# A change to a kernel

A Trainium2 kernel in raw Bass. Each change is traced through the code before it is run; then its result is given, and at the end why.

## The inputs

From the reference program:

~~~python
kernel_name = 'mk_early_fusion_embed_d1_tok_img512_r4_fb93b4'
~~~

The reference program's inputs, by name, type and shape:

~~~text
x: float32 [16, 1, 128, 128]
x_txt: int32 [16, 77]
mask_BS_f1_0: float32 [16, 77]
L0_tok_W1_w: float32 [128, 256]
L0_tok_W1_b: float32 [128]
L0_tok_W1_sw: float32 [128, 256]
L0_tok_W1_sb: float32 [128]
L0_tok_W2_w: float32 [128, 256]
L0_tok_W2_b: float32 [128]
L0_tok_W2_sw: float32 [128, 256]
L0_tok_W2_sb: float32 [128]
L0_tok_W3_w: float32 [128, 128]
L0_tok_W3_b: float32 [128]
L0_tok_eps_in1: float32 [256]
L0_tok_eps_out1: float32 [128]
L0_tok_eps_in2: float32 [256]
L0_tok_eps_out2: float32 [128]
L0_txt_item_emb: float32 [100001, 128]
L0_txt_pos_emb: float32 [200, 128]
L0_txt_Wq: float32 [4, 128, 128]
L0_txt_bq: float32 [4, 128]
L0_txt_Wk: float32 [4, 128, 128]
L0_txt_bk: float32 [4, 128]
L0_txt_Wv: float32 [4, 128, 128]
L0_txt_bv: float32 [4, 128]
L0_txt_Wo: float32 [4, 128, 128]
L0_txt_bo: float32 [4, 128]
L0_txt_ln1_g: float32 [4, 128]
L0_txt_ln1_b: float32 [4, 128]
L0_txt_ln2_g: float32 [4, 128]
L0_txt_ln2_b: float32 [4, 128]
L0_txt_W1: float32 [4, 128, 512]
L0_txt_b1: float32 [4, 512]
L0_txt_W2: float32 [4, 512, 128]
L0_txt_b2: float32 [4, 128]
L0_txt_lnf_g: float32 [128]
L0_txt_lnf_b: float32 [128]
L0_attn_w_qkv: float32 [384, 128]
L0_attn_b_qkv: float32 [384]
L0_attn_w_u: float32 [128, 128]
L0_attn_b_u: float32 [128]
L0_attn_w_out: float32 [128, 128]
L0_attn_b_out: float32 [128]
L0_ffn_gate_w: float32 [16, 128]
L0_ffn_expert_bias: float32 [16]
L0_ffn_shared_gate_up: float32 [256, 128]
L0_ffn_shared_down: float32 [128, 128]
L0_ffn_expert_gate_up: float32 [16, 256, 128]
L0_ffn_expert_down: float32 [16, 128, 128]
~~~

## The kernel

This version passes the check below. Parts that the changes do not touch are left out, as marked.

~~~python
from contextlib import ExitStack
import numpy as np
import concourse.bass as bass
from concourse import mybir
F32 = mybir.dt.float32
F32R = mybir.dt.float32r
BF16 = mybir.dt.bfloat16
I32 = mybir.dt.int32
U32 = mybir.dt.uint32
ALU = mybir.AluOpType
ACT = mybir.ActivationFunctionType
AX = mybir.AxisListType
P = 128
D = 128
B = 16
NH, HD = 8, 16
VW = HD + 1
LAYERS = 4
S_IMG, S_TXT = 64, 77
S_ALL = S_IMG + S_TXT
K_JOINT = S_ALL // 2 + 1
IMG_TILES = B * S_IMG // P
TXT_TOKENS = B * S_TXT
TXT_TILES = -(-TXT_TOKENS // P)
TILES = IMG_TILES + TXT_TILES
LAST_ROWS = TXT_TOKENS - (TXT_TILES - 1) * P
COLS = TILES * P
T0 = IMG_TILES * P
FF = 4
E = 16
CHUNK_TILES = 3
CHUNK = CHUNK_TILES * P
# ... lines 33 to 38 left out
EXP_CAP = 30.0
IMG_GROUPS = [(0, 4), (4, 4)]
TXT_GROUPS = [(8, 4), (12, 3), (15, 3)]
ALL_GROUPS = IMG_GROUPS + TXT_GROUPS
NG = len(TXT_GROUPS)
NI = len(IMG_GROUPS)
NA = len(ALL_GROUPS)
OUT_GROUPS = [(0, 4), (8, 4), (4, 2), (12, 3), (6, 2), (15, 3)]
NO = len(OUT_GROUPS)
# ... lines 48 to 59 stand in the diff
HIDDEN_BANKS, W2_BANKS = (2, 3, 5, 6, 7), (4, 1, 0)
C_ID, C_CAUSAL, C_JOINT, C_MASKL, C_HEAD, C_POS = 0, 128, 205, 276, 353, 361
C_IOTA = 489
C_ALL = 505
# ... lines 64 to 68 left out
JR_BV, JR_BO, JR_W3B, JR_FG, JR_FB, JR_EB = 0, 128, 256, 384, 512, 640
JR_ALL = 656
class Unit:
# ... lines 72 to 77 stand in the diff
    def __call__(self, k):
        return self.l * B + k
    def group(self, g):
        return self.l * (B // 4) + g
    def values(self):
        return self.l * 4 + 4
def build(nc, a, out):
    ctx = ExitStack()
    with ctx:
        def sb(name, shape, dt=F32):
            return ctx.enter_context(nc.sbuf_tensor(name, shape, dt))
        def sem(name):
            return ctx.enter_context(nc.semaphore(name))
        const = sb("const", [P, C_ALL])
# ... lines 92 to 99 left out
        eps_t = sb("eps_t", [P, TILES])
        half_t = sb("half_t", [P, TILES])
        x_tok = sb("x_tok", [P, TILES, D])
        x_norm = sb("x_norm", [P, TILES, D])
# ... lines 104 to 107 left out
        ctxT = sb("ctxT", [P, COLS])
# ... lines 109 to 124 left out
        jrow = sb("jrow", [P, JR_ALL])
# ... lines 126 to 139 left out
        with ExitStack() as early:
            def sbe(name, shape, dt=F32):
                return early.enter_context(nc.sbuf_tensor(name, shape, dt))
            v_txt = sbe("v_txt", [P, B, NH, VW])
            gelu_t = sbe("gelu_t", [P, 2, FF, 512])
# ... lines 145 to 150 left out
            patches = sbe("patches", [P, 2, T0])
            tok_w = sbe("tok_w", [P, 2, 2, D])
            tok_sw = sbe("tok_sw", [P, 2, 2, D])
            tok_w3 = sbe("tok_w3", [P, D])
            tok_b = sbe("tok_b", [P, 4])
            noise = sbe("noise", [P, 6 + 2 * D])
            noise_abs = sbe("noise_abs", [P, 6 + 2 * D])
# ... lines 158 to 163 stand in the diff
        w_lo = sb("w_lo", [P, E + 1, EW], F32R)
        h_hi = sb("h_hi", [P, COLS], F32R)
        h_lo = sb("h_lo", [P, COLS], F32R)
        hg_hi = sb("hg_hi", [P, 2, CHUNK], F32R)
        hg_lo = sb("hg_lo", [P, 2, CHUNK], F32R)
        gates = sb("gates", [P, TILES, 2 * E], F32R)
        ps = ctx.enter_context(nc.psum_tensor("ps", [P, 8, 512], F32))
        s_const = sem("s_const")
        s_tokin = sem("s_tokin")
# ... lines 173 to 179 stand in the diff
        whi_sb = sem("whi_sb")
        wlo_sb = sem("wlo_sb")
# ... lines 182 to 187 left out
        s_zero = sem("s_zero")
        s_masks = sem("s_masks")
        s_dve = sem("s_dve")
        s_act = sem("s_act")
# ... lines 192 to 202 stand in the diff
        ln_eps = sem("ln_eps")
        ln_rstd = sem("ln_rstd")
        xn_ready = sem("xn_ready")
# ... lines 206 to 229 left out
        txt_done = sem("txt_done")
# ... lines 231 to 247 left out
        def text_units():
            return [Unit(S_TXT, S_TXT, T0 + b * S_TXT, kview(b % 2, S_TXT), v_txt[:, b],
                         mask_l_bf[0:PAD_ROW + 1, :], txt_mask[0:PAD_ROW + 1, b, :],
                         (b % 4) * S_TXT, b) for b in range(B)]
# ... lines 252 to 321 left out
        def attend_act(act, units, at, evict_ctx, beside=lambda i: None):
            n = len(units)
            for i in range(n + 3):
                if 0 <= i - 1 < n:
                    u, j = units[i - 1], i - 1
                    act.wait_ge(pTb_psum, at(j + 1))
                    if j >= 2:
                        act.wait_ge(o_psum, at(j - 1))
                    nc.scalar.activation(probsT[0:u.nk, j % 2, 1, 0:4 * u.nq], ps[0:u.nk, 5, 0:4 * u.nq],
                                         ACT.Copy).then_inc(pTb_sb, 1)
                if i < n:
                    u = units[i]
                    act.wait_ge(shifted_sb, at(i + 1))
                    nc.scalar.activation(probs[0:u.nq, i % 2, :, 0:4 * u.nk], probs[0:u.nq, i % 2, :, 0:4 * u.nk],
                                         ACT.Exp).then_inc(probs_sb, 1)
                if 0 <= i - 3 < n and (i - 3) % 4 == 3:
                    act.wait_ge(c_psum, at(i - 2))
                    evict_ctx((i - 3) // 4)
                beside(i)
# ... lines 341 to 386 left out
        def tile_stats(t0, nt):
            for t in range(t0, t0 + nt):
                last = nc.vector.bn_stats(stats[:, t, :], x_tok[:, t, :])
            return last
        def norm_moments(dve, group, n):
            t0, nt = group
            dve.wait_ge(ln_stats, n)
            nc.vector.memset(wait_carrier[:], 0.0)
            for t in range(t0, t0 + nt):
                last = nc.vector.bn_aggr(mv[:, t, :], stats[:, t, :])
            last.then_inc(ln_mv, 1)
        def norm_apply(dve, group, n):
            t0, nt = group
            dve.wait_ge(ln_rstd, n)
            for t in range(t0, t0 + nt):
                last = nc.vector.tensor_scalar(x_norm[:, t, :], x_tok[:, t, :], mv[:, t, 0:1],
                                               rstd[:, t:t + 1], ALU.subtract, ALU.mult)
            last.then_inc(xn_ready, 1)
        def norm_root(pool, group, n):
            s = slice(group[0], group[0] + group[1])
            pool.wait_ge(ln_mv, n)
            nc.gpsimd.tensor_tensor(veps[:, s], mv[:, s, 1], eps_t[:, s], ALU.add).then_inc(ln_eps, 1)
            pool.wait_ge(ln_eps, n)
            nc.gpsimd.tensor_tensor(rstd[:, s], veps[:, s], half_t[:, s], ALU.pow).then_inc(ln_rstd, 1)
        def norm_transpose(pe, group, n, bank):
            t0, nt = group
            pe.wait_ge(xn_ready, n)
            for t in range(t0, t0 + nt):
                last = nc.tensor.transpose(ps[:, bank, (t - t0) * P:(t - t0 + 1) * P], x_norm[:, t, :], ident)
            last.then_inc(xT_psum, 1)
        def group_cols(group):
            return slice(group[0] * P, (group[0] + group[1]) * P)
        def bank_cols(bank, group, col=0):
            return ps[:, bank, col:col + group[1] * P].rearrange("p (t d) -> p t d", t=group[1])
        def project_tokens(weights, src, t0, nt, b, col=0):
            for t in range(t0, t0 + nt):
                last = nc.tensor.matmul(ps[:, b, col + (t - t0) * P:col + (t - t0 + 1) * P], src[:, t * P:(t + 1) * P],
                                        weights, start=True, stop=True)
            return last
        def row_of(r, n, rows=P):
            return r[0:rows].unsqueeze(1).broadcast_to([rows, n, r.shape[1]])
# ... lines 428 to 446 stand in the diff
            sp.dma_start(x_norm[:, IMG_TILES:TILES - 1, :],
                         a["pos"][0:n9, :].rearrange("(t p) d -> p t d", p=P)).then_inc(s_pos, 16)
            sp.dma_start(x_norm[0:LAST_ROWS, TILES - 1, :], a["pos"][n9:TXT_TOKENS, :]).then_inc(s_pos, 16)
# ... lines 450 to 455 stand in the diff
            with sp.Fori(1, LAYERS) as l:
                lo = l * P
                sp.wait_ge(v_psum, l * 4)
                sp.dma_start(w_qkv_t[:], a["w_qkv"][bass.ds(lo, P), :]).then_inc(s_wqkv, 16)
                sp.wait_ge(wo_psum, l * TXT_ADDS)
                sp.dma_start(w_o_t[:], a["w_o"][bass.ds(lo, P), :]).then_inc(s_wo, 16)
                sp.wait_ge(w1_psum, l * (NG * FF))
                sp.dma_start(w_1_t[:], a["w_1"][bass.ds(lo, P), :]).then_inc(s_w1, 16)
                sp.wait_ge(gelu_sb, l * (NG * FF))
                sp.dma_start(vec[:], a["vec"][bass.ds(lo, P), :]).then_inc(s_vec, 16)
                sp.wait_ge(bias_added, l * (1 + NG))
                sp.dma_start(row[:], a["row"][bass.ds(l, 1), :].broadcast_to([P, 3 * D])).then_inc(s_row, 16)
# ... lines 468 to 470 left out
            sp.wait_ge(w2_psum, LAYERS * NG)
            sp.wait_ge(bias_added, LAYERS * (1 + NG))
# ... lines 473 to 478 left out
            with sp.Fori(0, CHUNKS) as c:
                sp.wait_ge(final_sb, c + 2)
                sp.dma_start(out[bass.ds(c * CHUNK, CHUNK), :].rearrange("(t p) d -> p t d", p=P),
                             x_tok[:, bass.ds(c * CHUNK_TILES, CHUNK_TILES), :]).then_inc(s_out, 16)
            sp.wait_ge(s_out, 16 * CHUNKS)
        @block.gpsimd
        def _(pool):
            nc.gpsimd.memset(x_tok[:, TILES - 1, :], 0.0).then_inc(s_zero, 1)
            pool.wait_ge(s_idx, 32)
            pool.wait_ge(s_zero, 1)
            for t in range(TXT_TILES):
                rows = P if t < TXT_TILES - 1 else LAST_ROWS
# ... lines 491 to 506 stand in the diff
                        pool.wait_ge(k_sb, l * NG + {0: 1, 7: 2, 13: NG}[b])
# ... lines 508 to 510 left out
                    else:
# ... lines 512 to 531 stand in the diff
                                        row_of(jrow[:, JR_FG:JR_FG + D], nt), ALU.mult).then_inc(gained, 1)
# ... lines 533 to 542 stand in the diff
                if b >= 2:
# ... lines 544 to 550 stand in the diff
                if b in (11, 15):
                    for g in ((0, 1) if b == 11 else (2, 3)):
                        s = group_cols(OUT_GROUPS[g])
                        pool.wait_ge(silu_ctx, g + 1)
                        nc.gpsimd.tensor_tensor(uT[:, s], uT[:, s], hT[:, s], ALU.mult).then_inc(gated_sb, 1)
                for e in range(max(b - 2, 0), b - 1 if b < B - 1 else E + 1):
                    pool.wait_ge(whi_sb, e + 1)
# ... lines 558 to 564 stand in the diff
                nc.gpsimd.tensor_tensor(h_lo[:, s], hT[:, s], h_hi[:, s].bitcast(F32),
                                        ALU.subtract).then_inc(hlo_sb, 1)
            n = 2 * (E + 1)
            with pool.Fori(0, CHUNKS // 2) as c:
                for p in range(n):
# ... lines 570 to 572 left out
                    nc.gpsimd.tensor_tensor(hg_lo[:, p % 2, :], hg_t[:, p % 2, :], hg_hi[:, p % 2, :].bitcast(F32),
# ... lines 574 to 579 stand in the diff
            act.wait_ge(s_tokin, 16 * 7)
            nc.scalar.activation(noise_abs[:], noise[:], ACT.Abs).then_inc(s_act, 1)
# ... lines 582 to 591 stand in the diff
                                     ACT.Copy).then_inc(ctxT_sb, 1)
            def joint_ctx(g):
                wi, wt = 2 * S_IMG, 2 * S_TXT
                nc.scalar.activation(ctxT[:, g * wi:(g + 1) * wi], ps[:, 7, 0:wi], ACT.Copy)
                nc.scalar.activation(ctxT[:, T0 + g * wt:T0 + (g + 1) * wt], ps[:, 7, wi:wi + wt],
                                     ACT.Copy).then_inc(ctxT_sb, 1)
            def norm_out(group, n, bank, gain=None, shift=None):
                act.wait_ge(xT_psum, n)
                dst, src = hT[:, group_cols(group)], ps[:, bank, 0:group[1] * P]
                if gain is None:
                    ins = nc.scalar.activation(dst, src, ACT.Copy)
                else:
                    ins = nc.scalar.activation(dst, src, ACT.Identity, bias=shift, scale=gain)
                ins.then_inc(hT_sb, 1)
            with act.Fori(0, LAYERS) as l:
                act.wait_ge(s_vec, l * 16 + 16)
                for what, g in QK_ORDER:
# ... lines 609 to 611 left out
                    else:
                        act.wait_ge(k_psum, l * NG + (g + 1))
# ... lines 614 to 620 stand in the diff
                    if what == "T":
                        norm_out(TXT_GROUPS[f], l * (2 * NG) + (NG + f + 1), T2_BANKS[f],
# ... lines 623 to 628 left out
                    nt = TXT_GROUPS[g][1]
                    nc.scalar.activation(gelu_t[:, g % 2, f, 0:nt * P], ps[:, HIDDEN_BANKS[j % 5], 0:nt * P],
# ... lines 631 to 638 stand in the diff
                act.wait_ge(u_psum, g + 1)
                nc.scalar.activation(uT[:, group_cols(group)], ps[:, 7, 0:group[1] * P], ACT.Identity,
                                     bias=jvec[:, JV_BU:JV_BU + 1]).then_inc(u_sb, 1)
            def silu_context(groups, ctx_groups):
                act.wait_ge(ctxT_sb, LAYERS * 4 + ctx_groups)
                for group in groups:
                    s = group_cols(group)
                    nc.scalar.activation(hT[:, s], ctxT[:, s], ACT.Silu).then_inc(silu_ctx, 1)
# ... lines 647 to 673 left out
            with act.Fori(0, CHUNKS // 2) as c:
                for p in range(n + 4):
# ... lines 676 to 687 left out
                    if p >= 3 and (p - 3) % (E + 1) == E:
# ... lines 689 to 691 left out
                            act.wait_ge(oT_psum, c * 2 + 1)
# ... lines 693 to 719 stand in the diff
                    nc.tensor.matmul(ps[:, Q_BANKS[g], 0:nt * P], w_qkv_t[:, 0:D], rhs,
# ... lines 721 to 735 left out
                    last.then_inc(v_psum, 1)
# ... lines 737 to 755 stand in the diff
                            pe.wait_ge(s_w2, l * 16 + 16)
# ... lines 757 to 763 left out
                    else:
                        (t0, nt), j = TXT_GROUPS[what], what * FF + f
                        pe.wait_ge(hT_sb, l * (2 * NG) + (NG + what + 1))
                        if j >= 5:
                            pe.wait_ge(gelu_sb, l * (NG * FF) + (j - 4))
# ... lines 769 to 780 stand in the diff
                    if g >= 1:
                        before = 0 if m == 3 else LAYERS * NG
# ... lines 783 to 794 left out
            pe.wait_ge(q_sb, LAYERS * NG + NA)
            pe.wait_ge(k_sb, LAYERS * NG + NA)
            pe.wait_ge(u_sb, NA)
            pe.wait_ge(v_sb, LAYERS * 4 + 4)
            def added_joint(i):
                pe.wait_ge(x_joint, 1 + list(ALL_SPARE).index(i))
            def project_joint(i):
                t0, nt, ctx_groups = ALL_SPARE[i]
                pe.wait_ge(gated_sb, 2 if ctx_groups == 4 else 4)
                project_tokens(jw[:, 4 * D:5 * D], uT, t0, nt, 6, SPARE_COL).then_inc(wo_psum, 1)
            attend_pe(pe, joint_units(), Passed(LAYERS), lambda k: LAYERS * B + k, ALL_SPARE, project_joint,
                      added_joint)
            def logits(groups):
                for t0, nt in groups:
                    for t in range(t0, t0 + nt):
                        last = nc.tensor.matmul(ps[:, 6, t * E:(t + 1) * E], hT[:, t * P:(t + 1) * P], w_gate[:],
# ... lines 811 to 829 stand in the diff
            for g, (t0, nt) in enumerate(ALL_GROUPS):
# ... lines 831 to 834 left out
            pe.wait_ge(gT_sb, NA)
# ... lines 836 to 842 left out
            with pe.Fori(0, CHUNKS // 2) as c:
                for p in range(n + 4):
                    k, e = divmod(p, E + 1)
                    if p < n:
                        tok = bass.ds(c * (2 * CHUNK) + k * CHUNK, CHUNK)
# ... lines 848 to 876 left out
        def _(dve):
            chain = [0]
            def link(ins):
                chain[0] += 1
                ins.then_inc(s_dve, 1)
                dve.wait_ge(s_dve, chain[0])
            dve.wait_ge(s_const, 16)
# ... lines 884 to 893 left out
            nc.vector.tensor_scalar(
                v_txt[0:S_TXT, :, :, HD], pad_col1[0:S_TXT, :].unsqueeze(2).broadcast_to([S_TXT, B, NH]),
                1.0, None, ALU.add)
# ... lines 897 to 902 stand in the diff
            for m in range(2):
                for h in range(2):
                    nc.vector.scalar_tensor_tensor(
                        tok_sw[:, m, h, :], tok_sw[:, m, h, :], noise[:, 2 * m + h:2 * m + h + 1],
                        noise[:, 6 + m * D:6 + (m + 1) * D], ALU.mult, ALU.mult)
                last = nc.vector.scalar_tensor_tensor(tok_bn[:, m:m + 1], tok_b[:, 2 * m + 1:2 * m + 2],
# ... lines 909 to 955 stand in the diff
                for g, group in enumerate(TXT_GROUPS):
# ... lines 957 to 960 left out
                for j in range(4):
                    dve.wait_ge(v_psum, l * 4 + (j + 1))
                    nc.vector.tensor_tensor(
                        v_txt[0:S_TXT, 4 * j:4 * j + 4, :, 0:HD],
                        ps[0:S_TXT, V_BANKS[j], :].rearrange("p (b h w) -> p b h w", b=4, w=HD),
# ... lines 966 to 973 stand in the diff
                        if k == 0:
                            dve.wait_ge(bias_added, l * (1 + NG) + 1)
# ... lines 976 to 982 stand in the diff
                        norm_apply(dve, TXT_GROUPS[0], second_norm(1))
                    if i == 17:
                        norm_moments(dve, TXT_GROUPS[1], second_norm(2))
                attend_dve(dve, text_units(), lambda k: l * B + k, text_beside)
                t0, nt = TXT_GROUPS[2]
# ... lines 988 to 994 stand in the diff
                for g, (t0, nt) in enumerate(TXT_GROUPS):
                    dve.wait_ge(bias_added, l * (1 + NG) + (g + 2))
# ... lines 997 to 1003 stand in the diff
                norm_apply(dve, TXT_GROUPS[NG - 1], second_norm(2 * NG))
            def joint_q(g):
                group = ALL_GROUPS[g]
                dve.wait_ge(q_psum, LAYERS * NG + g + 1)
# ... lines 1008 to 1027 stand in the diff
                    v_joint[0:K_JOINT, 4 * j:4 * j + 4, :, 0:HD],
# ... lines 1029 to 1035 stand in the diff
                    t0, nt, _ = ALL_SPARE[i]
                    if k == 0:
                        dve.wait_ge(bias_added, LAYERS * (1 + NG) + 1)
                    dve.wait_ge(wo_psum, LAYERS * TXT_ADDS + k + 1)
                    nc.vector.tensor_tensor(x_tok[:, t0:t0 + nt, :], x_tok[:, t0:t0 + nt, :],
                                            bank_cols(6, (t0, nt), SPARE_COL), ALU.add).then_inc(x_joint, 1)
                    dve.wait_ge(x_joint, k + 1)
                    last = tile_stats(t0, nt)
                    if i in (23, 25, 30, 32):
                        last.then_inc(ln_stats, 1)
# ... lines 1046 to 1093 left out
            with dve.Fori(0, CHUNKS // 2) as c:
                for p in range(n + 4):
                    if p < n:
# ... lines 1097 to 1101 left out
                        ins = nc.vector.tensor_tensor((hg_t if shared else su_t)[:, p % 2, :], silu_t[:, p % 2, :],
# ... lines 1103 to 1199 left out
~~~

## The check

Each version is built for the chip and then run in the instruction-level simulator with its race detector on. The run must end, and the outputs must be finite and agree with the reference within bounds. A version can fail by a data race, a semaphore race, a deadlock, NaN or inf, wrong values, a read of memory that it has not written, or a refusal by the build. The simulator fills memory that was never written with NaN and refuses most reads of bytes that still belong to an earlier tile.

## Change 1, to the kernel above

~~~diff
--- before.py
+++ after.py
@@ -48,12 +48,16 @@
 OUT_EARLY = 4
 TXT_SPARE = {11: (8, 2, 2), 12: (10, 2, 2), 15: (12, 2, 3), 16: (14, 1, 3)}
 ALL_SPARE = {22: (0, 2, 4), 23: (2, 2, 4), 24: (8, 2, 4), 25: (10, 2, 4), 30: (4, 2, 6), 31: (12, 2, 6), 32: (14, 1, 6)}
+TOK_STEPS = {3: 0, 4: 1, 10: 2}
+TOK_TILES = IMG_TILES // LAYERS
 TXT_ADDS = len(TXT_SPARE) + 1
 ADDS = TXT_ADDS + NG
 SPARE_COL = NH * VW
 QK_ORDER = [("T", 0), ("T", 1), ("QK", 0), ("T", 2), ("QK", 1), ("QK", 2)]
 FFN_ORDER = ([("T", 0), (0, 0), (0, 1), ("T", 1), (0, 2), (0, 3), (1, 0), (1, 1), ("T", 2), (1, 2), (1, 3), ("W", 0)]
              + [(2, f) for f in range(FF)] + [("W", 1), ("W", 2)])
+JOINT_ORDER = [("T", 0), ("T", 1), ("QKU", 0), ("T", 2), ("QKU", 1), ("T", 3), ("QKU", 2), ("T", 4), ("QKU", 3),
+               ("QKU", 4)]
 Q_BANKS, K_BANKS, V_BANKS = (6, 4, 0), (7, 1, 2), (6, 7, 4, 5)
 T1_BANKS, T2_BANKS = (2, 3, 5), (0, 1, 0)
 OUT_BANKS = (0, 1, 2, 3, 5, 7)
@@ -72,6 +76,8 @@
     def __init__(self, nq, nk, qcol, kslot, vals, mask_l, mask_r, c_off, kexp_no):
         self.nq, self.nk, self.qcol, self.kslot, self.vals = nq, nk, qcol, kslot, vals
         self.mask_l, self.mask_r, self.c_off, self.kexp_no = mask_l, mask_r, c_off, kexp_no
+def norm_no(l, k):
+    return l * (2 * NG + 1) + k
 class Passed:
     def __init__(self, l):
         self.l = l
@@ -158,6 +164,17 @@
             noise_root = sbe("noise_root", [P, 6 + 2 * D])
             noise_sign = sbe("noise_sign", [P, 6 + 2 * D])
             tok_bn = sbe("tok_bn", [P, 2])
+            gate_t = sbe("gate_t", [P, TOK_TILES * P])
+            inner_t = sbe("inner_t", [P, TOK_TILES * P])
+            cap_t = sbe("cap_t", [P, TOK_TILES * P])
+            exp_t = sbe("exp_t", [P, TOK_TILES * P])
+            ratio_t = sbe("ratio_t", [P, TOK_TILES * P])
+            mid_t = sbe("mid_t", [P, TOK_TILES * P])
+            img_t = sbe("img_t", [P, TOK_TILES, D])
+            img_stats = sbe("img_stats", [P, TOK_TILES, 6])
+            img_mv = sbe("img_mv", [P, TOK_TILES, 2])
+            img_veps = sbe("img_veps", [P, TOK_TILES])
+            img_rstd = sbe("img_rstd", [P, TOK_TILES])
             pos_b = sbe("pos_b", [P, D])
         w_stage = sb("w_stage", [P, STAGE, EW])
         w_hi = sb("w_hi", [P, E + 1, EW], F32R)
@@ -173,7 +190,7 @@
         s_idx = sem("s_idx")
         s_txtin = sem("s_txtin")
         s_pos = sem("s_pos")
-        s_gather = sem("s_gather")
+        s_gather = [sem(f"s_gather{g}") for g in range(NG)]
         s_joint = sem("s_joint")
         s_gate = sem("s_gate")
         s_expert = [sem(f"s_expert{k}") for k in range(STAGE)]
@@ -192,11 +209,16 @@
         noise_ready = sem("noise_ready")
         tokw_ready = sem("tokw_ready")
         tok_psum = sem("tok_psum")
-        tok_min = sem("tok_min")
+        tok_taken = sem("tok_taken")
+        tok_cap = sem("tok_cap")
         tok_exp = sem("tok_exp")
+        tok_num = sem("tok_num")
+        tok_den = sem("tok_den")
+        tok_rec = sem("tok_rec")
+        tok_part = sem("tok_part")
         tok_mid = sem("tok_mid")
-        tok_out = sem("tok_out")
-        img_ready = sem("img_ready")
+        img_stat = sem("img_stat")
+        embedded = sem("embedded")
         x_upd = sem("x_upd")
         ln_stats = sem("ln_stats")
         ln_mv = sem("ln_mv")
@@ -428,19 +450,11 @@
         block = ctx.enter_context(nc.Block())
         @block.sync
         def _(sp):
-            sp.dma_start(const[:], a["const"]).then_inc(s_const, 16)
             sp.dma_start(idx[:, 0:TXT_TILES - 1],
                          a["tokens"]).then_inc(s_idx, 16)
             sp.dma_start(idx[0:LAST_ROWS, TXT_TILES - 1:TXT_TILES],
                          a["tokens_end"]).then_inc(s_idx, 16)
-            sp.dma_start(noise[:, 0:6], a["noise_cols"]).then_inc(s_tokin, 16)
-            sp.dma_start(noise[:, 6:6 + 2 * D], a["noise_rows"].broadcast_to([P, 2 * D])).then_inc(s_tokin, 16)
-            sp.dma_start(tok_w[:].rearrange("p m c o -> p (m c o)"), a["tok_w"]).then_inc(s_tokin, 16)
-            sp.dma_start(tok_sw[:].rearrange("p m c o -> p (m c o)"), a["tok_sw"]).then_inc(s_tokin, 16)
-            sp.dma_start(tok_w3[:], a["tok_w3"]).then_inc(s_tokin, 16)
-            sp.dma_start(tok_b[:], a["tok_b"]).then_inc(s_tokin, 16)
-            sp.dma_start(patches[:].rearrange("p c t -> p (c t)"), a["patches"]).then_inc(s_tokin, 16)
-            sp.dma_start(jrow[:], a["jrow"].broadcast_to([P, JR_ALL])).then_inc(s_joint, 16)
+            sp.dma_start(const[:], a["const"]).then_inc(s_const, 16)
             sp.dma_start(pad_in[PAD_ROW:PAD_ROW + 1, :], a["pad_row"]).then_inc(s_txtin, 16)
             sp.dma_start(pad_col[0:S_TXT, :], a["pad_col"]).then_inc(s_txtin, 16)
             n9 = (TXT_TILES - 1) * P
@@ -450,6 +464,7 @@
             sp.dma_start(w_qkv_t[:], a["w_qkv"][0:P, :]).then_inc(s_wqkv, 16)
             sp.dma_start(vec[:], a["vec"][0:P, :]).then_inc(s_vec, 16)
             sp.dma_start(row[:], a["row"][0:1, :].broadcast_to([P, 3 * D])).then_inc(s_row, 16)
+            sp.dma_start(patches[:].rearrange("p c t -> p (c t)"), a["patches"]).then_inc(s_tokin, 16)
             sp.dma_start(w_o_t[:], a["w_o"][0:P, :]).then_inc(s_wo, 16)
             sp.dma_start(w_1_t[:], a["w_1"][0:P, :]).then_inc(s_w1, 16)
             sp.dma_start(w_2_t[:].rearrange("p f d -> p (f d)"), a["w_2"][0:P, :]).then_inc(s_w2, 16)
@@ -491,16 +506,17 @@
                 pool.indirect_dma_start(
                     out=x_tok[0:rows, IMG_TILES + t, :], out_offset=None, in_=a["item_emb"],
                     in_offset=bass.IndirectOffsetOnAxis(ap=idx[0:rows, t:t + 1], axis=0)
-                ).then_inc(s_gather, 16)
-            nc.gpsimd.memset(ctxT[:, T0 + TXT_TOKENS:COLS], 0.0).then_inc(s_zero, 1)
+                ).then_inc(s_gather[0 if t < 4 else 1 if t < 7 else 2], 16)
             nc.gpsimd.memset(eps_t[:], EPS).then_inc(s_zero, 1)
             nc.gpsimd.memset(half_t[:], -0.5).then_inc(s_zero, 1)
+            pool.wait_ge(s_zero, 3)
+            for g, group in enumerate(TXT_GROUPS):
+                norm_root(pool, group, g + 1)
+            nc.gpsimd.memset(ctxT[:, T0 + TXT_TOKENS:COLS], 0.0).then_inc(s_zero, 1)
             nc.gpsimd.memset(v_joint[:], 1.0).then_inc(s_zero, 1)
             nc.gpsimd.memset(gateT[:].bitcast(F32), 0.0).then_inc(s_zero, 1)
             pool.wait_ge(s_zero, 6)
             pool.wait_ge(s_const, 16)
-            for g, group in enumerate(TXT_GROUPS):
-                norm_root(pool, group, g + 1)
             with pool.Fori(0, LAYERS) as l:
                 for b in range(B):
                     if b in (0, 7, 13):
@@ -512,20 +528,32 @@
                         pool.wait_ge(scores_psum, l * B + (b - 1))
                     spread_keys(b % 2, S_TXT, [(T0 + b * S_TXT, S_TXT)])
                     if b == 3:
-                        pool.wait_ge(xn_ready, l * (2 * NG) + NG)
+                        pool.wait_ge(xn_ready, norm_no(l, NG))
                         pool.wait_ge(s_row, l * 16 + 16)
                         nc.gpsimd.tensor_tensor(x_tok[:, IMG_TILES:, :], x_tok[:, IMG_TILES:, :],
                                                 row_of(row[:, R_BO:R_BO + D], TXT_TILES),
                                                 ALU.add).then_inc(bias_added, 1)
+                    if b == 7:
+                        pool.wait_ge(tok_num, l + 1)
+                        nc.gpsimd.tensor_tensor(ratio_t[:], ratio_t[:], gate_t[:], ALU.mult).then_inc(tok_part, 1)
+                        pool.wait_ge(tok_part, l * 2 + 1)
+                        nc.gpsimd.tensor_tensor(ratio_t[:], ratio_t[:], inner_t[:], ALU.mult).then_inc(tok_part, 1)
+                    if b == 13:
+                        pool.wait_ge(ln_mv, norm_no(l, NG + 1))
+                        nc.gpsimd.tensor_tensor(img_veps[:], img_mv[:, :, 1], eps_t[:, 0:TOK_TILES],
+                                                ALU.add).then_inc(ln_eps, 1)
+                        pool.wait_ge(ln_eps, norm_no(l, NG + 1))
+                        nc.gpsimd.tensor_tensor(img_rstd[:], img_veps[:], half_t[:, 0:TOK_TILES],
+                                                ALU.pow).then_inc(ln_rstd, 1)
                 for g, group in enumerate(TXT_GROUPS):
-                    norm_root(pool, group, l * (2 * NG) + (NG + g + 1))
+                    norm_root(pool, group, norm_no(l, NG + g + 2))
                 for g, (t0, nt) in enumerate(TXT_GROUPS):
-                    pool.wait_ge(xn_ready, l * (2 * NG) + (NG + g + 1))
+                    pool.wait_ge(xn_ready, norm_no(l, NG + g + 2))
                     nc.gpsimd.tensor_tensor(x_tok[:, t0:t0 + nt, :], x_tok[:, t0:t0 + nt, :],
                                             row_of(row[:, R_B2:R_B2 + D], nt), ALU.add).then_inc(bias_added, 1)
                 for g, group in enumerate(TXT_GROUPS):
-                    norm_root(pool, group, l * (2 * NG) + (2 * NG + g + 1))
-            base = LAYERS * 2 * NG + NG
+                    norm_root(pool, group, norm_no(l, 2 * NG + g + 2))
+            base = norm_no(LAYERS, NG)
             for g, (t0, nt) in enumerate(TXT_GROUPS):
                 pool.wait_ge(xn_ready, base - NG + g + 1)
                 nc.gpsimd.tensor_tensor(x_norm[:, t0:t0 + nt, :], x_norm[:, t0:t0 + nt, :],
@@ -533,10 +561,8 @@
                 pool.wait_ge(gained, g + 1)
                 nc.gpsimd.tensor_tensor(x_tok[:, t0:t0 + nt, :], x_norm[:, t0:t0 + nt, :],
                                         row_of(jrow[:, JR_FB:JR_FB + D], nt), ALU.add).then_inc(txt_done, 1)
-                if g < NI:
-                    norm_root(pool, IMG_GROUPS[g], base + g + 1)
             for g, group in enumerate(TXT_GROUPS):
-                norm_root(pool, group, base + NI + g + 1)
+                norm_root(pool, group, base + g + 1)
             for b in range(B):
                 if b == 0:
                     pool.wait_ge(k_sb, LAYERS * NG + NA)
@@ -544,7 +570,7 @@
                     pool.wait_ge(scores_psum, LAYERS * B + 2 * (b - 1))
                 spread_keys(b % 2, K_JOINT, [(b * S_IMG, S_IMG), (T0 + b * S_TXT, K_JOINT - S_IMG)])
                 if b == 3:
-                    pool.wait_ge(xn_ready, base + NA)
+                    pool.wait_ge(xn_ready, base + NG)
                     pool.wait_ge(s_joint, 48)
                     nc.gpsimd.tensor_tensor(x_tok[:], x_tok[:], row_of(jrow[:, JR_BO:JR_BO + D], TILES),
                                             ALU.add).then_inc(bias_added, 1)
@@ -558,7 +584,7 @@
                     nc.gpsimd.tensor_tensor(w_lo[:, e, :], w_stage[:, e % STAGE, :], w_hi[:, e, :].bitcast(F32),
                                             ALU.subtract).then_inc(wlo_sb, 1)
             for g, group in enumerate(OUT_GROUPS):
-                norm_root(pool, group, base + NA + g + 1)
+                norm_root(pool, group, base + NG + g + 1)
             for g, group in enumerate(OUT_GROUPS):
                 s = group_cols(group)
                 pool.wait_ge(hhi_sb, g + 1)
@@ -574,6 +600,13 @@
                                             ALU.subtract).then_inc(hglo_sb, 1)
         @block.scalar
         def _(act):
+            act.dma_start(noise[:, 0:6], a["noise_cols"]).then_inc(s_tokin, 16)
+            act.dma_start(noise[:, 6:6 + 2 * D], a["noise_rows"].broadcast_to([P, 2 * D])).then_inc(s_tokin, 16)
+            act.dma_start(tok_w[:].rearrange("p m c o -> p (m c o)"), a["tok_w"]).then_inc(s_tokin, 16)
+            act.dma_start(tok_sw[:].rearrange("p m c o -> p (m c o)"), a["tok_sw"]).then_inc(s_tokin, 16)
+            act.dma_start(tok_w3[:], a["tok_w3"]).then_inc(s_tokin, 16)
+            act.dma_start(tok_b[:], a["tok_b"]).then_inc(s_tokin, 16)
+            act.dma_start(jrow[:], a["jrow"].broadcast_to([P, JR_ALL])).then_inc(s_joint, 16)
             act.dma_start(jw[:], a["jw"]).then_inc(s_joint, 16)
             act.dma_start(jvec[:], a["jvec"]).then_inc(s_joint, 16)
             act.dma_start(w_gate[:], a["w_gate"]).then_inc(s_gate, 16)
@@ -582,10 +615,6 @@
             nc.scalar.activation(noise_sign[:], noise[:], ACT.Sign).then_inc(s_act, 1)
             act.wait_ge(s_act, 2)
             nc.scalar.activation(noise_root[:], noise_abs[:], ACT.Sqrt).then_inc(noise_ready, 1)
-            for c in range(2):
-                act.wait_ge(tok_min, c + 1)
-                nc.scalar.activation(gelu_t[:, 0, 2 * c, :], gelu_t[:, 0, 2 * c + 1, :],
-                                     ACT.Exp).then_inc(tok_exp, 1)
             def text_ctx(g):
                 w = 4 * S_TXT
                 nc.scalar.activation(ctxT[:, T0 + g * w:T0 + (g + 1) * w], ps[:, 7, 0:w],
@@ -614,7 +643,11 @@
                         nc.scalar.activation(kT[:, group_cols(TXT_GROUPS[g])],
                                              ps[:, K_BANKS[g], 0:TXT_GROUPS[g][1] * P],
                                              ACT.Identity, bias=vec[:, V_BK:V_BK + 1]).then_inc(k_sb, 1)
-                attend_act(act, text_units(), lambda k: l * B + k, text_ctx)
+                def text_beside(i):
+                    if i == 5:
+                        act.wait_ge(tok_cap, l + 1)
+                        nc.scalar.activation(exp_t[:], cap_t[:], ACT.Exp).then_inc(tok_exp, 1)
+                attend_act(act, text_units(), lambda k: l * B + k, text_ctx, text_beside)
                 for what, f in FFN_ORDER:
                     if what == "W":
                         continue
@@ -631,8 +664,11 @@
                                          ACT.Gelu, bias=vec[:, V_BF + f:V_BF + f + 1]).then_inc(gelu_sb, 1)
             base = LAYERS * 2 * NG
             act.wait_ge(s_joint, 48)
-            for g, group in enumerate(ALL_GROUPS):
-                norm_out(group, base + g + 1, g)
+            for what, g in JOINT_ORDER:
+                group = ALL_GROUPS[g]
+                if what == "T":
+                    norm_out(group, base + g + 1, g)
+                    continue
                 act.wait_ge(k_psum, LAYERS * NG + g + 1)
                 nc.scalar.activation(kT[:, group_cols(group)], ps[:, 6, 0:group[1] * P], ACT.Identity,
                                      bias=jvec[:, JV_BK:JV_BK + 1]).then_inc(k_sb, 1)
@@ -693,27 +729,14 @@
                         nc.scalar.activation(oT_t[:], ps[:, 6 + k, 0:CHUNK], ACT.Copy).then_inc(oT_sb, 1)
         @block.tensor
         def _(pe):
-            pe.wait_ge(tokw_ready, 1)
             pe.wait_ge(s_const, 16)
-            for c in range(2):
-                for m in range(2):
-                    for h in range(2):
-                        last = nc.tensor.matmul(ps[:, 2 * m + c, :], tok_w[:, m, h, :],
-                                                patches[:, h, c * 512:(c + 1) * 512],
-                                                start=(h == 0), stop=(h == 1))
-                last.then_inc(tok_psum, 1)
-            for c in range(2):
-                pe.wait_ge(tok_mid, c + 1)
-                project_tokens(tok_w3[:], gelu_t[:, 1, 0:2, :].rearrange("p a t -> p (a t)"), 4 * c, 4,
-                               4 + c).then_inc(tok_out, 1)
-            pe.wait_ge(img_ready, 2)
             pe.wait_ge(s_masks, 1)
             with pe.Fori(0, LAYERS) as l:
                 pe.wait_ge(s_wqkv, l * 16 + 16)
                 for what, g in QK_ORDER:
                     t0, nt = TXT_GROUPS[g]
                     if what == "T":
-                        norm_transpose(pe, TXT_GROUPS[g], l * (2 * NG) + (g + 1), T1_BANKS[g])
+                        norm_transpose(pe, TXT_GROUPS[g], norm_no(l, g + 1), T1_BANKS[g])
                         continue
                     pe.wait_ge(hT_sb, l * (2 * NG) + (g + 1))
                     rhs = hT[:, t0 * P:(t0 + nt) * P]
@@ -737,19 +760,39 @@
                 pe.wait_ge(q_sb, l * NG + NG)
                 pe.wait_ge(k_sb, l * NG + NG)
                 def added(i):
-                    pe.wait_ge(x_upd, l * ADDS + (1 + 1 + list(TXT_SPARE).index(i)))
+                    if i in TOK_STEPS:
+                        pe.wait_ge(tok_taken, l * 3 + (TOK_STEPS[i] + 1))
+                    else:
+                        pe.wait_ge(x_upd, l * ADDS + (1 + list(TXT_SPARE).index(i)))
                 def project(i):
+                    if i in TOK_STEPS:
+                        k = TOK_STEPS[i]
+                        if k < 2:
+                            if k == 0:
+                                pe.wait_ge(tokw_ready, 1)
+                                pe.wait_ge(s_tokin, 16 * 7)
+                            tok = bass.ds(l * (TOK_TILES * P) + k * P, P)
+                            for m in range(2):
+                                at = SPARE_COL + m * P
+                                for h in range(2):
+                                    last = nc.tensor.matmul(ps[:, 6, at:at + P], tok_w[:, m, h, :],
+                                                            patches[:, h, tok], start=(h == 0), stop=(h == 1))
+                            last.then_inc(tok_psum, 1)
+                        else:
+                            pe.wait_ge(tok_mid, l + 1)
+                            project_tokens(tok_w3[:], mid_t, 0, TOK_TILES, 6, SPARE_COL).then_inc(tok_psum, 1)
+                        return
                     t0, nt, ctx_groups = TXT_SPARE[i]
                     pe.wait_ge(s_wo, l * 16 + 16)
                     pe.wait_ge(ctxT_sb, l * 4 + ctx_groups)
                     project_tokens(w_o_t[:], ctxT, t0, nt, 6, SPARE_COL).then_inc(wo_psum, 1)
-                attend_pe(pe, text_units(), Passed(l), lambda k: l * B + k, TXT_SPARE, project, added)
+                attend_pe(pe, text_units(), Passed(l), lambda k: l * B + k, [*TXT_SPARE, *TOK_STEPS], project, added)
                 pe.wait_ge(ctxT_sb, l * 4 + 4)
                 project_tokens(w_o_t[:], ctxT, TXT_GROUPS[2][0], TXT_GROUPS[2][1], 4).then_inc(wo_psum, 1)
                 pe.wait_ge(s_w1, l * 16 + 16)
                 for what, f in FFN_ORDER:
                     if what == "T":
-                        norm_transpose(pe, TXT_GROUPS[f], l * (2 * NG) + (NG + f + 1), T2_BANKS[f])
+                        norm_transpose(pe, TXT_GROUPS[f], norm_no(l, NG + f + 2), T2_BANKS[f])
                     elif what == "W":
                         t0, nt = TXT_GROUPS[f]
                         if f == 0:
@@ -769,12 +812,15 @@
                         nc.tensor.matmul(ps[:, HIDDEN_BANKS[j % 5], 0:nt * P], w_1_t[:, f * D:(f + 1) * D],
                                          hT[:, t0 * P:(t0 + nt) * P], start=True, stop=True
                                          ).then_inc(w1_psum, 1)
-            base = LAYERS * 2 * NG + NG
+            base = norm_no(LAYERS, NG)
             hbase = LAYERS * 2 * NG
             pe.wait_ge(s_joint, 48)
-            pe.wait_ge(x_upd, LAYERS * ADDS + 1)
-            for g, (t0, nt) in enumerate(ALL_GROUPS):
-                norm_transpose(pe, (t0, nt), base + g + 1, g)
+            pe.wait_ge(x_upd, LAYERS * ADDS)
+            for what, g in JOINT_ORDER:
+                t0, nt = ALL_GROUPS[g]
+                if what == "T":
+                    norm_transpose(pe, (t0, nt), base + max(g + 1 - NI, 0), g)
+                    continue
                 pe.wait_ge(hT_sb, hbase + g + 1)
                 rhs = hT[:, t0 * P:(t0 + nt) * P]
                 for m, b, psum_sem, sb_sem in ((0, 5, q_psum, q_sb), (1, 6, k_psum, k_sb), (3, 7, u_psum, u_sb)):
@@ -811,19 +857,19 @@
                                                 start=True, stop=True)
                 return last
             for g in range(2):
-                norm_transpose(pe, OUT_GROUPS[g], base + NA + g + 1, OUT_BANKS[g])
+                norm_transpose(pe, OUT_GROUPS[g], base + NG + g + 1, OUT_BANKS[g])
             pe.wait_ge(gated_sb, NO)
             for g in (4, 5):
                 t0, nt = OUT_GROUPS[g]
                 last = project_tokens(jw[:, 4 * D:5 * D], uT, t0, nt, 4 if g == 4 else 5)
                 last.then_inc(wo_psum, 1)
             for g in (2, 3):
-                norm_transpose(pe, OUT_GROUPS[g], base + NA + g + 1, OUT_BANKS[g])
+                norm_transpose(pe, OUT_GROUPS[g], base + NG + g + 1, OUT_BANKS[g])
             pe.wait_ge(s_gate, 16)
             pe.wait_ge(hT_sb, hbase + NA + OUT_EARLY)
             logits(OUT_GROUPS[:OUT_EARLY])
             for g in (4, 5):
-                norm_transpose(pe, OUT_GROUPS[g], base + NA + g + 1, OUT_BANKS[g])
+                norm_transpose(pe, OUT_GROUPS[g], base + NG + g + 1, OUT_BANKS[g])
             pe.wait_ge(hT_sb, hbase + NA + NO)
             logits(OUT_GROUPS[OUT_EARLY:]).then_inc(lg_psum, 1)
             pe.wait_ge(gates_sb, 1)
@@ -897,6 +943,21 @@
             link(nc.vector.tensor_tensor(gsum[:, 0:E], ident[:, 0:E], ident[:, E:2 * E], ALU.add))
             nc.vector.tensor_copy(select[:], gsum[:, 0:E].unsqueeze(2).broadcast_to([P, E, P])
                                   ).then_inc(s_masks, 1)
+            dve.wait_ge(s_pos, 32)
+            for g, (t0, nt) in enumerate(TXT_GROUPS):
+                dve.wait_ge(s_gather[g], 16 * nt)
+                if g < NG - 1:
+                    last = nc.vector.tensor_tensor(x_tok[:, t0:t0 + nt, :], x_tok[:, t0:t0 + nt, :],
+                                                   x_norm[:, t0:t0 + nt, :], ALU.add)
+                else:
+                    m = slice(t0, TILES - 1)
+                    nc.vector.tensor_tensor(x_tok[:, m, :], x_tok[:, m, :], x_norm[:, m, :], ALU.add)
+                    last = nc.vector.tensor_tensor(x_tok[0:LAST_ROWS, TILES - 1, :], x_tok[0:LAST_ROWS, TILES - 1, :],
+                                                   x_norm[0:LAST_ROWS, TILES - 1, :], ALU.add)
+                last.then_inc(embedded, 1)
+                dve.wait_ge(embedded, g + 1)
+                tile_stats(t0, nt).then_inc(ln_stats, 1)
+                norm_moments(dve, (t0, nt), g + 1)
             dve.wait_ge(noise_ready, 1)
             dve.wait_ge(s_tokin, 16 * 7)
             link(nc.vector.tensor_tensor(noise[:], noise_root[:], noise_sign[:], ALU.mult))
@@ -909,47 +970,67 @@
                                                       noise[:, 4 + m:5 + m], tok_b[:, 2 * m:2 * m + 1],
                                                       ALU.mult, ALU.add)
             link(last)
+            nc.vector.tensor_tensor(tok_w[:], tok_w[:], tok_sw[:], ALU.add).then_inc(tokw_ready, 1)
             dve.wait_ge(s_joint, 48)
-            nc.vector.tensor_tensor(tok_w[:], tok_w[:], tok_sw[:], ALU.add).then_inc(tokw_ready, 1)
-            nc.vector.tensor_tensor(pos_b[:], const[:, C_POS:C_POS + D], jrow[:, JR_W3B:JR_W3B + D], ALU.add)
-            dve.wait_ge(s_gather, 16 * TXT_TILES)
-            dve.wait_ge(s_pos, 32)
-            m = slice(IMG_TILES, TILES - 1)
-            nc.vector.tensor_tensor(x_tok[:, m, :], x_tok[:, m, :], x_norm[:, m, :], ALU.add)
-            nc.vector.tensor_tensor(x_tok[0:LAST_ROWS, TILES - 1, :], x_tok[0:LAST_ROWS, TILES - 1, :],
-                                    x_norm[0:LAST_ROWS, TILES - 1, :], ALU.add).then_inc(x_upd, 1)
-            for c in range(2):
-                dve.wait_ge(tok_psum, c + 1)
-                nc.vector.tensor_scalar(gelu_t[:, 0, 2 * c + 1, :], ps[:, c, :], tok_bn[:, 0:1], EXP_CAP,
-                                        ALU.add, ALU.min).then_inc(tok_min, 1)
-            for c in range(2):
-                dve.wait_ge(tok_exp, c + 1)
-                t = gelu_t[:, 0, 2 * c, :]
-                w2 = gelu_t[:, 0, 2 * c + 1, :]
-                w = gelu_t[:, 1, 2, :]
-                link(nc.vector.scalar_tensor_tensor(w, t, 2.0, t, ALU.add, ALU.mult))
-                link(nc.vector.tensor_scalar(w2, w, 2.0, None, ALU.add))
-                link(nc.vector.reciprocal(t, w2))
-                link(nc.vector.tensor_tensor(w2, w, t, ALU.mult))
-                link(nc.vector.scalar_tensor_tensor(t, ps[:, c, :], tok_bn[:, 0:1], w2, ALU.add, ALU.mult))
-                nc.vector.scalar_tensor_tensor(gelu_t[:, 1, c, :], ps[:, 2 + c, :], tok_bn[:, 1:2], t,
-                                               ALU.add, ALU.mult).then_inc(tok_mid, 1)
-            for c in range(2):
-                dve.wait_ge(tok_out, c + 1)
-                nc.vector.tensor_tensor(x_tok[:, 4 * c:4 * c + 4, :],
-                                        ps[:, 4 + c, :].rearrange("p (t d) -> p t d", t=4),
-                                        row_of(pos_b[:], 4), ALU.add).then_inc(img_ready, 1)
+            link(nc.vector.tensor_tensor(pos_b[:], const[:, C_POS:C_POS + D], jrow[:, JR_W3B:JR_W3B + D], ALU.add))
+            for g, group in enumerate(TXT_GROUPS):
+                norm_apply(dve, group, g + 1)
             def take_stats(tiles, n, group_done):
                 dve.wait_ge(x_upd, n)
                 last = tile_stats(*tiles)
                 if group_done:
                     last.then_inc(ln_stats, 1)
-            dve.wait_ge(x_upd, 1)
-            for g, group in enumerate(TXT_GROUPS):
-                tile_stats(*group).then_inc(ln_stats, 1)
-                norm_moments(dve, group, g + 1)
-            for g, group in enumerate(TXT_GROUPS):
-                norm_apply(dve, group, g + 1)
+            def tokenize(i, l):
+                if i in (3, 4):
+                    k = i - 3
+                    dve.wait_ge(tok_psum, l * 3 + (k + 1))
+                    for m, dst in enumerate((gate_t, inner_t)):
+                        last = nc.vector.tensor_scalar(dst[:, k * P:(k + 1) * P],
+                                                       ps[:, 6, SPARE_COL + m * P:SPARE_COL + (m + 1) * P],
+                                                       tok_bn[:, m:m + 1], None, ALU.add)
+                    last.then_inc(tok_taken, 1)
+                if i == 4:
+                    dve.wait_ge(tok_taken, l * 3 + 2)
+                    nc.vector.tensor_scalar(cap_t[:], gate_t[:], EXP_CAP, None, ALU.min).then_inc(tok_cap, 1)
+                if i == 6:
+                    dve.wait_ge(tok_exp, l + 1)
+                    nc.vector.scalar_tensor_tensor(ratio_t[:], exp_t[:], 2.0, exp_t[:], ALU.add, ALU.mult
+                                                   ).then_inc(tok_num, 1)
+                    dve.wait_ge(tok_num, l + 1)
+                    nc.vector.tensor_scalar(exp_t[:], ratio_t[:], 2.0, None, ALU.add).then_inc(tok_den, 1)
+                if i in (7, 8):
+                    h = slice((i - 7) * P, (i - 6) * P)
+                    dve.wait_ge(tok_den, l + 1)
+                    nc.vector.reciprocal(cap_t[:, h], exp_t[:, h]).then_inc(tok_rec, 1)
+                if i == 9:
+                    dve.wait_ge(tok_rec, l * 2 + 2)
+                    dve.wait_ge(tok_part, l * 2 + 2)
+                    nc.vector.tensor_tensor(mid_t[:], ratio_t[:], cap_t[:], ALU.mult).then_inc(tok_mid, 1)
+                if i == 10:
+                    dve.wait_ge(tok_psum, l * 3 + 3)
+                    out_ps = bank_cols(6, (0, TOK_TILES), SPARE_COL)
+                    nc.vector.tensor_tensor(x_tok[:, bass.ds(l * TOK_TILES, TOK_TILES), :], out_ps,
+                                            row_of(pos_b[:], TOK_TILES), ALU.add)
+                    nc.vector.tensor_tensor(img_t[:], out_ps, row_of(pos_b[:], TOK_TILES), ALU.add
+                                            ).then_inc(tok_taken, 1)
+                if i == 11:
+                    dve.wait_ge(tok_taken, l * 3 + 3)
+                    nc.vector.memset(wait_carrier[:], 0.0)
+                    for t in range(TOK_TILES):
+                        last = nc.vector.bn_stats(img_stats[:, t, :], img_t[:, t, :])
+                    last.then_inc(img_stat, 1)
+                    dve.wait_ge(img_stat, l + 1)
+                    nc.vector.memset(wait_carrier[:], 0.0)
+                    for t in range(TOK_TILES):
+                        last = nc.vector.bn_aggr(img_mv[:, t, :], img_stats[:, t, :])
+                    last.then_inc(ln_mv, 1)
+                if i == 15:
+                    dve.wait_ge(ln_rstd, norm_no(l, NG + 1))
+                    for t in range(TOK_TILES):
+                        last = nc.vector.tensor_scalar(x_norm[:, bass.ds(l * TOK_TILES + t, 1), :],
+                                                       img_t[:, t:t + 1, :], img_mv[:, t, 0:1],
+                                                       img_rstd[:, t:t + 1], ALU.subtract, ALU.mult)
+                    last.then_inc(xn_ready, 1)
             with dve.Fori(0, LAYERS) as l:
                 dve.wait_ge(s_row, l * 16 + 16)
                 dve.wait_ge(s_vec, l * 16 + 16)
@@ -966,8 +1047,11 @@
                         row[0:S_TXT, R_BV:R_BV + D].rearrange("p (h w) -> p h w", w=HD).unsqueeze(1)
                         .broadcast_to([S_TXT, 4, NH, HD]), ALU.add).then_inc(v_sb, 1)
                 def second_norm(k):
-                    return l * (2 * NG) + (NG + k)
+                    return norm_no(l, NG + 1 + k)
                 def text_beside(i):
+                    tokenize(i, l)
+                    add_context(i)
+                def add_context(i):
                     if i in TXT_SPARE:
                         k = list(TXT_SPARE).index(i)
                         t0, nt, _ = TXT_SPARE[i]
@@ -976,7 +1060,7 @@
                         dve.wait_ge(wo_psum, l * TXT_ADDS + (k + 1))
                         nc.vector.tensor_tensor(x_tok[:, t0:t0 + nt, :], x_tok[:, t0:t0 + nt, :],
                                                 bank_cols(6, (t0, nt), SPARE_COL), ALU.add).then_inc(x_upd, 1)
-                        take_stats((t0, nt), l * ADDS + (k + 2), i in (12, 16))
+                        take_stats((t0, nt), l * ADDS + (k + 1), i in (12, 16))
                     if i == 13:
                         norm_moments(dve, TXT_GROUPS[0], second_norm(1))
                     if i == 16:
@@ -988,7 +1072,7 @@
                 dve.wait_ge(wo_psum, l * TXT_ADDS + TXT_ADDS)
                 nc.vector.tensor_tensor(x_tok[:, t0:t0 + nt, :], x_tok[:, t0:t0 + nt, :], bank_cols(4, (t0, nt)),
                                         ALU.add).then_inc(x_upd, 1)
-                take_stats((t0, nt), l * ADDS + (TXT_ADDS + 1), True)
+                take_stats((t0, nt), l * ADDS + TXT_ADDS, True)
                 norm_moments(dve, TXT_GROUPS[2], second_norm(3))
                 norm_apply(dve, TXT_GROUPS[1], second_norm(2))
                 norm_apply(dve, TXT_GROUPS[2], second_norm(3))
@@ -997,7 +1081,7 @@
                     dve.wait_ge(w2_psum, l * NG + (g + 1))
                     nc.vector.tensor_tensor(x_tok[:, t0:t0 + nt, :], x_tok[:, t0:t0 + nt, :],
                                             bank_cols(W2_BANKS[g], (t0, nt)), ALU.add).then_inc(x_upd, 1)
-                    take_stats((t0, nt), l * ADDS + (TXT_ADDS + g + 2), True)
+                    take_stats((t0, nt), l * ADDS + (TXT_ADDS + g + 1), True)
                     norm_moments(dve, (t0, nt), second_norm(NG + g + 1))
                     if g >= 1:
                         norm_apply(dve, TXT_GROUPS[g - 1], second_norm(NG + g))
@@ -1008,20 +1092,19 @@
                 nc.vector.tensor_scalar(qT[:, group_cols(group)], ps[:, 5, 0:group[1] * P],
                                         jvec[:, JV_BQ:JV_BQ + 1], float(Q_SCALE), ALU.add, ALU.mult
                                         ).then_inc(q_sb, 1)
-            base = LAYERS * 2 * NG + NG
-            dve.wait_ge(img_ready, 2)
-            for g, group in enumerate(ALL_GROUPS):
-                if g >= NI:
-                    dve.wait_ge(txt_done, g - NI + 1)
+            base = norm_no(LAYERS, NG)
+            for g in range(NG):
+                group = TXT_GROUPS[g]
+                dve.wait_ge(txt_done, g + 1)
                 tile_stats(*group).then_inc(ln_stats, 1)
                 norm_moments(dve, group, base + g + 1)
-                if g >= 1:
-                    norm_apply(dve, ALL_GROUPS[g - 1], base + g)
-                if g >= 2:
-                    joint_q(g - 2)
-            norm_apply(dve, ALL_GROUPS[NA - 1], base + NA)
-            joint_q(NA - 2)
-            joint_q(NA - 1)
+                if g == 0:
+                    joint_q(0)
+                norm_apply(dve, group, base + g + 1)
+                if g == 1:
+                    joint_q(1)
+            for g in (2, 3, 4):
+                joint_q(g)
             for j in range(4):
                 dve.wait_ge(v_psum, LAYERS * 4 + j + 1)
                 nc.vector.tensor_tensor(
@@ -1029,7 +1112,7 @@
                     ps[0:K_JOINT, 1 + j, :].rearrange("p (b h w) -> p b h w", b=4, w=HD),
                     jrow[0:K_JOINT, JR_BV:JR_BV + D].rearrange("p (h w) -> p h w", w=HD).unsqueeze(1)
                     .broadcast_to([K_JOINT, 4, NH, HD]), ALU.add).then_inc(v_sb, 1)
-            out_base = base + NA
+            out_base = base + NG
             def joint_beside(i):
                 if i in ALL_SPARE:
                     k = list(ALL_SPARE).index(i)
~~~

### Trace

1. Hunks in diff order.
- Constants: `TOK_STEPS = {3: 0, 4: 1, 10: 2}`, `TOK_TILES` = 8 // 4 = 2, `JOINT_ORDER`, and `norm_no(l, k)` = 7l + k where 6l + k stood.
- Buffers: `gate_t`, `inner_t`, `cap_t`, `exp_t`, `ratio_t`, `mid_t` and the `img_*` tiles. Semaphores: `s_gather` becomes a list, and `tok_taken`, `tok_cap`, `tok_num`, `tok_den`, `tok_rec`, `tok_part`, `img_stat`, `embedded` are new.
- SP and ACT: seven loads move to ACT, and `patches` is issued later.
- Pool: early norm roots first, two products on `ratio_t` at b == 7, an image norm root at b == 13, renumbered waits.
- ACT: one `Exp` per layer at i == 5, and `JOINT_ORDER`.
- PE: tokenizer matmuls into bank 6 from column 136 at steps 3, 4 and 10.
- DVE: early embedding per group, `tokenize`, renumbered norms, three joint norms.

2. Setup semaphores. `s_tokin`: ACT issues two noise loads, `tok_w`, `tok_sw`, `tok_w3` and `tok_b`, which is 6, and SP issues `patches`, giving 7 × 16. Every printed wait asks for the full 112. `s_joint` gets `jrow`, `jw` and `jvec`, which is 48. `s_zero`: the `x_tok`, `eps_t` and `half_t` memsets give 3 before `wait_ge(s_zero, 3)`; `ctxT`, `v_joint` and `gateT` give 6. The totals fit.

3. Early embedding. `s_gather` receives 4, 3 and 3 gathers, matching `16 * nt`. `embedded` gates the statistics. `s_pos` at 32 covers both position loads into `x_norm`, and `norm_apply` overwrites `x_norm` only after `ln_rstd`, which descends from those adds through `embedded`, `ln_stats` and `ln_mv`. Early `ln_stats` and `ln_mv` reach 3. Closed.

4. `x_upd`: the opening increment is gone. `ADDS` = 5 + 3 = 8; spare adds give 1 to 4, the bank-4 add 5, the FFN adds 6 to 8. `take_stats` waits l·8 + (k + 1), then +5, then +6 to +8; PE waits 32 at the end. These agree.

5. Bank 6 columns: 136 + 2 × 128 = 392, within 512. Step k is taken by DVE under `tok_psum` l·3 + k + 1, and `added` makes PE wait for `tok_taken`. Where `attend_pe` places `added` is not printed, so the exact point where PE resumes on the bank cannot be checked.

6. Layer 0, the `tokenize` chain. After `Exp`, DVE at i == 6 runs `scalar_tensor_tensor(ratio_t[:], exp_t[:], 2.0, ...)` with `.then_inc(tok_num, 1)`. It then waits `tok_num` 1 and issues `tensor_scalar(exp_t[:], ratio_t[:], 2.0, None, ALU.add).then_inc(tok_den, 1)`, which reads all 256 columns of `ratio_t`. Pool at b == 7 runs `pool.wait_ge(tok_num, l + 1)` and then `tensor_tensor(ratio_t[:], ratio_t[:], gate_t[:], ALU.mult)`, which writes those 256 columns in place.

7. Does anything order the DVE read before the Pool write? `tok_num` = 1 releases both engines at once. `tok_den`, the increment that follows the read, is waited on only by DVE at i in (7, 8). Pool's other printed waits at this trip are `k_sb` at 2 and, where it applies, `scores_psum` at 6: ACT evictions and PE scores for units 0 to 5. Neither increment names the `exp_t` instruction, and PE's sixth score can come before DVE's step 6. The Trainium skill's overview page says engines run as independent processors and that unsynchronised access to the same memory is a real hazard. The suspicion stays open: a write after read on `ratio_t`, ordered by nothing printed. If Pool wins, the denominator uses a scaled numerator. The same pair recurs in each layer.

8. The rest of the chain: Pool's second product waits `tok_part` 1; DVE's `mid_t` waits `tok_part` 2 and `tok_rec` 2. The next layer's writes to `gate_t` and `inner_t` follow that wait in DVE order. Only the `ratio_t` pair lacks an edge.

9. Norm counts. `ln_mv`, `ln_eps`, `ln_rstd` and `xn_ready`: early 1 to 3, image 4, second norms 5 to 7, FFN norms 8 to 10. Pool's `norm_no` values match, with the image root at b == 13 before the text roots.

10. Does `ln_stats` also advance by 7 a layer? `norm_moments`, unchanged, opens with `dve.wait_ge(ln_stats, n)`. The image statistics at i == 11 end in `last.then_inc(img_stat, 1)`, not `ln_stats`. In layer 0 `ln_stats` is 3 after setup; i == 11 has `group_done` False, and i == 12 makes it 4. At i == 13 DVE calls `norm_moments(dve, TXT_GROUPS[0], second_norm(1))` with `norm_no(0, 5)` = 5. The fifth increment comes from DVE itself at i == 16, behind this wait. DVE would stop there for ever. In the old numbering n was 4, which matched.

11. The joint part inherits the shortfall: `ln_stats` would be 27 + 1 against a wait of 32. `JOINT_ORDER` transposes group g before its QKU step, and `max(g + 1 - NI, 0)` fits the image norms being finished in the layers. No further fault appears in the printed lines.

12. Ranking. Two faults stand. The hang at i == 13 of layer 0 is certain if the run gets that far. The `ratio_t` conflict lies at i == 6 of the same layer: both engines are released by the same increment, and the missing edge is missing on every schedule, so a race detector meets it before DVE reaches i == 13. The forecast is a data race first, with the deadlock the close alternative should the detector not stop the run at that point.

Verdict before the run: it fails with a data race (chance of passing: 2 in 100).

### Result

The version failed with a data race.

~~~text
RaceCondition: Single-core race (core 0)
WRITE(ratio_t) without proper synchronization with prior op READ(ratio_t) which is DVE instruction #99, but this WRITE is only synchronized with DVE instructions through #98.
Prior Instruction I-4291 : DVE TensorScalarPtr wait:S[tok_num]>=R[DVE_tmp_4286] out=[dt.float32@exp_t_set:[[256, 128], [1, 256]]] in=[dt.float32@ratio_t_set:[[256, 128], [1, 256]], 2] op0=AluOpType.add reverse0=False op1=AluOpType.bypass reverse1=False apply_transpose=False is_tensor_scalar_addr=False is_scalar_tensor_tensor=False is_tensor_tensor_scan=False negate_second_output=False  update:S[tok_den]++1
Current Instruction I-297 :  PL TensorTensor wait:S[tok_num]>=R[Pool_tmp_294] out=[dt.float32@ratio_t_set:[[256, 128], [1, 256]]] in=[dt.float32@ratio_t_set:[[256, 128], [1, 256]], dt.float32@gate_t_set:[[256, 128], [1, 256]]] op=AluOpType.mult  update:S[tok_part]++1
~~~

## Trying a fix

Steps 6 and 7 found it: DVE #99, I-4291, reads `ratio_t`; Pool I-297 writes it, synchronized only through #98, whose `tok_num` released both. Pool needs the reader's `tok_den`. Step 10's missing `ln_stats` count is mended too, by moving image statistics onto it.

~~~diff
--- before.py
+++ after.py
@@ -218,5 +218,4 @@
         tok_part = sem("tok_part")
         tok_mid = sem("tok_mid")
-        img_stat = sem("img_stat")
         embedded = sem("embedded")
         x_upd = sem("x_upd")
@@ -535,5 +534,5 @@
                                                 ALU.add).then_inc(bias_added, 1)
                     if b == 7:
-                        pool.wait_ge(tok_num, l + 1)
+                        pool.wait_ge(tok_den, l + 1)
                         nc.gpsimd.tensor_tensor(ratio_t[:], ratio_t[:], gate_t[:], ALU.mult).then_inc(tok_part, 1)
                         pool.wait_ge(tok_part, l * 2 + 1)
@@ -1019,6 +1018,6 @@
                     for t in range(TOK_TILES):
                         last = nc.vector.bn_stats(img_stats[:, t, :], img_t[:, t, :])
-                    last.then_inc(img_stat, 1)
-                    dve.wait_ge(img_stat, l + 1)
+                    last.then_inc(ln_stats, 1)
+                    dve.wait_ge(ln_stats, norm_no(l, NG + 1))
                     nc.vector.memset(wait_carrier[:], 0.0)
                     for t in range(TOK_TILES):
~~~

`tok_den` rises once a layer, after the read, and DVE needs nothing from Pool between the two increments, so no cycle appears. `ln_stats` gains 4 at i == 11 of layer 0, then 5 at 12 and 6 at 16, hence 7 a layer and 32 for the first joint norm. The remaining risk is a later fault in lines not printed, chiefly bank 6 handling in `attend_pe`. Chance of passing: 79 in 100.

The patched version passed the check.

The run confirms that the patched version ends with agreeing values and no race reported; it was not run on a chip. Waiting for `tok_den` cures the `ratio_t` fault, because that increment follows the last read of the old numerator. Pool's first product no longer overlaps the denominator step. The `ln_stats` hunk rests on the printed counts, as no run tested it alone.

## Why change 1 failed

An increment on a compute instruction orders what its waiter does after that engine's compute instructions up to the one that carries it, not after later ones; a later read needs an increment that is ordered after it. This follows from the message and from the overview page of the Trainium skill: engines run independently, and unsynchronized access to the same memory is a hazard. Before the change the whole chain after `Exp` ran on DVE, with `link` between its steps, so no other engine could overwrite the numerator. On a chip the denominator could be built from a numerator already scaled by the gate, so a chip could give wrong values too (not run).

The trace in hindsight. Steps 6 and 7 decided it, and the message confirms the pair. Step 10's second fault, `ln_stats` at 4 against a wait of 5 at i == 13 in layer 0, follows from the printed counts; no run shows it, since the race was reported first. The patched version does not have it: the image statistics now increment `ln_stats`, and DVE waits `norm_no(l, NG + 1)`, which is 4 in layer 0. Recounted, 28 against 32 in step 11 is also right. Step 5 left open what the unprinted part of `attend_pe` does; the failing run does not settle that, and the patched version passed with those lines unchanged.

To carry over. When one engine overwrites a buffer that another engine reads, check that the write is ordered after every read of the old value, by a wait that counts an increment ordered after those reads. The increment of the writer that feeds both engines does not give that order.
